# A change to a kernel

A Trainium2 kernel in raw Bass. Each change is traced through the code before it is run; then its result is given, and at the end why.

## The inputs

From the reference program:

~~~python
kernel_name = 'mk_gnn_preln_d2_gnn_r8_8e4a7e'
_drawn_inputs = setup_inputs
def setup_inputs(seed: int=0):
    np.random.seed(seed)
    _w = jnp.asarray
    def _rec_inputs():
        import jax
        import jax.numpy as jnp
        _gk = jax.random.key(seed)
        x = -0.0002117 + 1 * jax.random.normal(jax.random.fold_in(_gk, 1), (3125, 1024), jnp.float32)
        src = jax.random.randint(jax.random.fold_in(_gk, 2), (50000,), 0, 3125, jnp.int32)
        dst = jax.random.randint(jax.random.fold_in(_gk, 3), (50000,), 0, 3125, jnp.int32)
        _o = jnp.argsort(dst, stable=True)
        src = src[_o]
        dst = dst[_o]
        return (x, src, dst)
    x, src, dst = _rec_inputs()
    def _L0_gnn_setup():
        import jax, jax.numpy as jnp
        import numpy as np
        N = 3125
        E = 50000
        H = 4
        C = 256
        D_IN = 1024
        NEG_SLOPE = 0.2
        key = jax.random.key(seed)
        k1, k2, k3, k4, k5, k6 = jax.random.split(key, 6)
        x = jax.random.normal(k1, (N, D_IN), dtype=jnp.float32)
        edge_index = jax.random.randint(k2, (2, E), 0, N, dtype=jnp.int64)
        scale = 1.0 / np.sqrt(D_IN)
        W = jax.random.normal(k3, (D_IN, H * C), dtype=jnp.float32) * scale
        att_src = jax.random.normal(k4, (H, C), dtype=jnp.float32) * 0.1
        att_dst = jax.random.normal(k5, (H, C), dtype=jnp.float32) * 0.1
        bias = jax.random.normal(k6, (H * C,), dtype=jnp.float32) * 0.01
        return {'x': x, 'edge_index': edge_index, 'W': W, 'att_src': att_src, 'att_dst': att_dst, 'bias': bias}
    _L0_gnn_all = _L0_gnn_setup()
    _L0_gnn_in = {k: v for k, v in _L0_gnn_all.items() if k in ('W', 'att_src', 'att_dst', 'bias')}
    del _L0_gnn_all
    def _L1_gnn_setup():
        import jax, jax.numpy as jnp
        import numpy as np
        NEG_SLOPE = 0.1
        EPS = 1e-05
        key = jax.random.key(seed)
        k1, k2, k3, k4, k5 = jax.random.split(key, 5)
        N, E, DIN, DOUT = (1250, 20000, 1024, 1024)
        x = jax.random.normal(k1, (N, DIN), dtype=jnp.float32)
        W = jax.random.normal(k2, (DIN, DOUT), dtype=jnp.float32) * 0.02
        a = jax.random.normal(k3, (1, 2 * DOUT), dtype=jnp.float32) * 0.02
        src = jax.random.randint(k4, (E,), 0, N, dtype=jnp.int64)
        dst = jax.random.randint(k5, (E,), 0, N, dtype=jnp.int64)
        return {'x': x, 'W': W, 'a': a, 'src': src, 'dst': dst}
    _L1_gnn_all = _L1_gnn_setup()
    _L1_gnn_in = {k: v for k, v in _L1_gnn_all.items() if k in ('W', 'a')}
    del _L1_gnn_all
    return {'x': x, 'src': src, 'dst': dst, 'L0_gnn_W': _L0_gnn_in['W'], 'L0_gnn_att_src': _L0_gnn_in['att_src'], 'L0_gnn_att_dst': _L0_gnn_in['att_dst'], 'L0_gnn_bias': _L0_gnn_in['bias'], 'L1_gnn_W': _L1_gnn_in['W'], 'L1_gnn_a': _L1_gnn_in['a']}
def setup_inputs(seed=0):
    import zlib
    import numpy as np
    out = dict(_drawn_inputs(seed))
    spreads = {}
    factors = {'L0_gnn_bias': 7.729, 'L1_gnn_a': 4.539}
    for name, (base, spread) in spreads.items():
        noise = np.random.default_rng([zlib.crc32(name.encode()), seed]).standard_normal(out[name].shape)
        drawn = base * np.exp(spread * noise) if base else spread * noise
        out[name] = jnp.asarray(drawn.astype(out[name].dtype))
    for name, factor in factors.items():
        out[name] = (out[name] * factor).astype(out[name].dtype)
    return out
~~~

## The kernel

This version passes the check below. Parts that the changes do not touch are left out, as marked.

~~~python
from contextlib import ExitStack
import concourse.bass as bass
from concourse import mybir
F32 = mybir.dt.float32
F32R = mybir.dt.float32r
BF16 = mybir.dt.bfloat16
F16 = mybir.dt.float16
U32 = mybir.dt.uint32
I32 = mybir.dt.int32
ALU = mybir.AluOpType
ACT = mybir.ActivationFunctionType
AX_X = mybir.AxisListType.X
P = 128
N = 3125
D = 1024
H = 4
C = D // H
# ... lines 18 to 23 left out
TILES = -(-N // P)
NP = TILES * P
TAIL = N - (TILES - 1) * P
KC = D // P
HALF = 512
# ... lines 29 to 31 left out
GW = GT * P
# ... lines 33 to 39 left out
NWP = TILES * QW
RC = 5
OWN = RC - 1
# ... lines 43 to 51 left out
BLK = 392
EJ = 4
EQ = BLK // EJ
EPAD = BLK * P
CHUNKS = 28
CW = EPAD // CHUNKS
CB = BLK // CHUNKS
# ... lines 59 to 63 left out
RUN = P // RUNS
# ... lines 65 to 80 left out
    def then(ins, sem):
        seen[sem.name] = seen.get(sem.name, 0) + 1
        ins.then_inc(sem, 1)
        eng.wait_ge(sem, seen[sem.name])
    return then
def build(nc, x, src, dst, w0, att_src, att_dst, bias, w1, a1, out):
# ... lines 87 to 97 left out
    with ExitStack() as ctx:
        ident = ctx.enter_context(nc.sbuf_tensor("ident", [P, P], F32))
        flag = ctx.enter_context(nc.sbuf_tensor("flag", [1, 1], I32))
        with ExitStack() as sparse:
            def sb(name, shape, dt=F32):
                return sparse.enter_context(nc.sbuf_tensor(name, shape, dt))
# ... lines 104 to 131 left out
def lists_and_project(nc, x, src, dst, w0, att_src, att_dst, w1, a1, pack_d, last_d, win_d, va_d, list_d,
                      table0, ident, found, found_last, shift, idx0, idx0_last, idx0_first, idx0_last_first, loc0,
                      loc0_last, a_src, a_dst, iota, nid, near16):
    LEN = EJ * P
    AHEAD = 3
# ... lines 137 to 140 left out
    with ExitStack() as ctx:
        ctx.enter_context(nc.cleanup_on_exit())
        def sb(name, shape, dt=F32):
            return ctx.enter_context(nc.sbuf_tensor(name, shape, dt))
        def sem(name):
            return nc.alloc_semaphore("p_" + name)
        with ExitStack() as early:
# ... lines 148 to 155 left out
            sw_f = eb("sw_f", [EQ, LEN])
            pay_f = eb("pay_f", [EQ, LEN])
        w_low = sb("w0_low", [P, KC, D], F32R)
        w_high = sb("w0_high", [P, KC, D], F32R)
# ... lines 160 to 164 left out
        hT_high = [sb(f"hT_high{k}", [P, KC, P], F32R) for k in range(2)]
        hT_low = [sb("hT_low0", [P, KC, P], F32R)]
        with ExitStack() as early:
# ... lines 168 to 173 stand in the diff
        var = [sb(f"var_l0_{k}", [P, 1]) for k in range(2)]
        std = [sb(f"std_l0_{k}", [P, 1]) for k in range(2)]
        rstd = [sb(f"rstd_l0_{k}", [P, 1]) for k in range(2)]
        nbias = [sb(f"nbias_l0_{k}", [P, 1]) for k in range(2)]
        eps = sb("eps", [P, 1])
        tail_pack = sb("tail_pack", [TAIL_ROWS // 2, 2 * PULL], I32)
# ... lines 180 to 188 stand in the diff
        sign = sb("sign", [P, 1])
        region0 = sb("region0", [P, 1])
# ... lines 191 to 198 left out
        ones16 = sb("ones16", [P, 1], F16)
        wid = sb("wid", [P, 1])
# ... lines 201 to 211 left out
        sw_T = sb("sw_T", [P, BLK], I32)
        pay_T = sb("pay_T", [P, BLK], I32)
        field_T = sb("field_T", [P, BLK], I32)
        win_T = sb("win_T", [P, BLK], F16)
# ... lines 216 to 231 left out
        nought = ctx.enter_context(nc.psum_tensor("nought", [P, HALF], F32))
        mm = ctx.enter_context(nc.psum_tensor("mm", [P, D], F32))
        small = ctx.enter_context(nc.psum_tensor("small", [P, HALF], F32))
        tp = [ctx.enter_context(nc.psum_tensor(f"tp{k}", [P, HALF], F32)) for k in range(2)]
        aux = [ctx.enter_context(nc.psum_tensor(f"aux{k}", [P, HALF], F32)) for k in range(2)]
        w_in = [sem(f"w_in{k}") for k in range(KC)]
        w_rounded = sem("w_rounded")
        w_split = sem("w_split")
# ... lines 240 to 245 left out
        va0_kept = sem("va0_kept")
# ... lines 247 to 255 left out
        h_used = sem("h_used")
        hT_done = sem("hT_done")
# ... lines 258 to 263 stand in the diff
        row_out = [sem(f"row_out{k}") for k in range(2)]
        pads_set = sem("pads_set")
# ... lines 266 to 278 left out
        parts_ready = sem("parts_ready")
        parts_turned = sem("parts_turned")
        parts_kept = sem("parts_kept")
# ... lines 282 to 291 left out
        chunk_in = [sem(f"chunk_in{k}") for k in range(AHEAD)]
        chunk_used = sem("chunk_used")
        scanned = sem("scanned")
        placed_done = sem("placed_done")
        ranked = sem("ranked")
# ... lines 297 to 310 left out
        near, inside, valid, idx_f = (lines[:, k * CAP:(k + 1) * CAP] for k in range(4))
        field = lines[:, 4 * CAP:5 * CAP].bitcast(I32)
# ... lines 313 to 319 stand in the diff
            own = next(g for g in (chunks_of(i) for i in range(-1, TILES)) if c in g)
            return own[0], own[-1] + 1
        def packed_at(c):
            n = c - group(c)[0]
            return aux[1][0:NWP, 2 * n * SPAN:2 * (n + 1) * SPAN]
        @block.sync
        def _(sp):
            def in_blocks(line, j, size=EQ):
                return line[j * EQ * P:(j * EQ + size) * P].rearrange("(q i) -> q i", i=P)
# ... lines 329 to 334 left out
            def load_chunk(c):
                if c == 0:
                    sp.wait_ge(win_out, 16 * EJ)
                if c >= AHEAD:
                    sp.wait_ge(chunk_used, c - AHEAD + 1)
                sp.dma_start(chunk[c % AHEAD][:, :], win_d[0:1, c * CW:(c + 1) * CW].to_broadcast([NWP, CW]))\
                    .then_inc(chunk_in[c % AHEAD], 16)
            load(0)
            sp.wait_ge(pads_set, 2)
            for e_sb, e_in in ((d_i, dst), (s_i, src)):
# ... lines 345 to 347 left out
                sp.dma_start(e_sb[0:whole, (EJ - 1) * P:LEN], in_blocks(e_in, EJ - 1, whole)).then_inc(edges_in, 16)
# ... lines 349 to 371 left out
            sp.wait_ge(last_out, 16 * EJ)
# ... lines 373 to 393 left out
        def _(pool):
            pool.memset(d_i[:, :], PAD_NODE).then_inc(pads_set, 1)
            pool.memset(s_i[:, :], PAD_NODE).then_inc(pads_set, 1)
            pool.memset(ident[:, :], 0.0).then_inc(ident_zero, 1)
# ... lines 398 to 417 left out
            def split_scores(i):
                k = i % 2
                parts16 = row[k][:, D + H:ROW0].bitcast(BF16).rearrange("p (h j) -> p h j", j=PARTS)
                pool.wait_ge(scores_kept, 2 * i + 2)
# ... lines 422 to 431 left out
            pool.wait_ge(pack_out, 16 * (EJ + 1))
            for j in range(1 + RUNS):
                cols = slice(OWN * P + (j - 1) * RUN, OWN * P + j * RUN) if j else slice(0, OWN * P)
# ... lines 435 to 446 left out
        def _(act):
# ... lines 448 to 468 left out
            def keep_transposed(i, k):
                act.wait_ge(h_used, 2 * i + k + 1)
                if i >= 2:
                    act.wait_ge(scored, i - 1)
                act.activation(hT_high[i % 2][:, k * half:(k + 1) * half, :].rearrange("p k n -> p (k n)"), tp[k][:, :],
                               ACT.Copy).then_inc(hT_done, 1)
            def keep_turned_w(c):
                for k in range(2):
# ... lines 477 to 479 left out
                    act.activation(wT[k][:, :], tp[k][:, :], ACT.Copy).then_inc(wT_kept, 1)
            def round_w(c):
                act.wait_ge(w_in[c], 16)
                if c == half:
                    act.wait_ge(last_done, 1)
                    act.wait_ge(pack_out, 16 * (EJ + 1))
                    act.wait_ge(win_done, 1)
                    act.wait_ge(parts_turned, 2)
                act.activation(w_high[:, c, :], w_sb[:, c, :], ACT.Copy).then_inc(w_rounded, 1)
            def keep_xp(i):
                k = i % 2
                act.wait_ge(mm_done, i + 1)
# ... lines 492 to 497 stand in the diff
                act.dma_start(rows(table0, i), row[i % 2][:, :]).then_inc(row_out[i % 2], 16)
# ... lines 499 to 501 left out
            keep_transposed(0, 0)
# ... lines 503 to 532 stand in the diff
                        .then_inc(list_kept, 1)
                    act.activation(loc0[:, :, :].rearrange("p c w -> p (c w)"), aux[1][:, 0:RC * NWP], ACT.Copy)\
                        .then_inc(list_kept, 1)
            act.wait_ge(va_turned, 1)
            act.activation(att_rows[:, :], aux[0][0:2 * KC, 0:P], ACT.Copy).then_inc(va_kept, 1)
# ... lines 538 to 541 left out
        def _(pe):
            def transpose_h(i, k):
# ... lines 544 to 549 left out
                for n in range(half):
                    c = k * half + n
                    last = pe.transpose(tp[k][:, n * P:(n + 1) * P], ht[i % 2][:, c * P:(c + 1) * P], ident[:, :])
                last.then_inc(h_used, 1)
            def multiply(i, part):
                k = i % 2
                pe.wait_ge(hT_done, 2 * i + part + 1)
# ... lines 557 to 585 stand in the diff
                          start=c == 0, stop=False, skip_group_check=True)
                last = pe.matmul(scores[:, 0:2 * H], hT_low[k][:, c, :], va0[:, c, 0, :], start=False, stop=c == KC - 1,
                                 skip_group_check=True)
                if c == KC - 1:
                    last.then_inc(scored, 1)
            def turn_w(c, k):
# ... lines 592 to 598 left out
                for n in range(half):
                    b = k * half + n
                    last = pe.transpose(tp[k][:, n * P:(n + 1) * P], w_sb[:, c, b * P:(b + 1) * P],
                                        ident[:, :])
                last.then_inc(wT_turned, 1)
            def apply_att(c, k):
                pe.wait_ge(wT_kept, 2 * c + k + 1)
                by_head = va_sums.rearrange("p (k j h) -> p k h j", k=KC, j=2)
                for n in range(half):
                    b = k * half + n
# ... lines 609 to 614 stand in the diff
                first, _ = group(c)
                if first >= 1:
# ... lines 617 to 623 stand in the diff
                chunks = chunks_of(i - 3)
                count = len(chunks) * CB
# ... lines 626 to 637 left out
            def turn_lists(ranks, runs):
# ... lines 639 to 641 left out
                for n, (lists, shared) in enumerate(((idx_f, idx_f[:, OWN * P:CAP]), (near, from_back[:, :]))):
                    for c in range(RC):
                        last = pe.transpose(aux[n][:, c * NWP:(c + 1) * NWP],
                                            lists[:, c * P:(c + 1) * P] if c < OWN else shared, ident[0:NWP, 0:NWP])
                    last.then_inc(list_turned, 1)
                pe.wait_ge(list_kept, 2)
            pe.wait_ge(ident_set, 1)
            transpose_h(0, 0)
# ... lines 650 to 660 stand in the diff
            pe.wait_ge(att_kept, 1)
            for c in range(KC):
                for k in range(2):
# ... lines 664 to 675 stand in the diff
                for c in chunks_of(i - 1):
                    add_ranks(c)
# ... lines 678 to 681 left out
            pe.transpose(aux[0][0:2 * KC, 0:P], va[:, :], ident[:, :]).then_inc(va_turned, 1)
        @block.vector
        def _(dve):
# ... lines 685 to 694 left out
            def split_h(i, k):
                dve.wait_ge(hT_done, 2 * i + k + 1)
                part = slice(k * half, (k + 1) * half)
                dve.tensor_tensor(hT_low[i % 2][:, part, :].rearrange("p k n -> p (k n)"), tp[k][:, :],
                                  hT_high[i % 2][:, part, :].bitcast(F32).rearrange("p k n -> p (k n)"),
                                  ALU.subtract).then_inc(low_done, 1)
            def split_w(c):
                dve.wait_ge(w_rounded, c + 1)
                dve.wait_ge(wT_turned, 2 * c + 2)
                dve.tensor_tensor(w_low[:, c, :], w_sb[:, c, :], w_high[:, c, :].bitcast(F32),
                                  ALU.subtract).then_inc(w_split, 1)
            def split_va():
                dve.wait_ge(va0_kept, 1)
# ... lines 708 to 715 stand in the diff
            def split_edges():
                dve.wait_ge(edges_in, 160)
                then(dve.tensor_scalar(part_i[0][:, :], d_i[:, :], 5, None, ALU.logical_shift_right), part_done)
                dve.tensor_copy(last16[:, :, :].rearrange("q j r -> q (j r)"),
                                part_i[0][:, :].rearrange("q (r i) -> q r i", i=PULL)[:, :, PULL - 1])\
                    .then_inc(last_done, 1)
                then(dve.tensor_scalar(part_i[1][:, :], s_i[:, :], 5, None, ALU.logical_shift_right), part_done)
                dve.tensor_copy(win16[:, :], part_i[1][:, :]).then_inc(win_done, 1)
                dve.scalar_tensor_tensor(out=pack[:, :], in0=d_i[:, :], scalar=float(PAD_NODE + 1), in1=s_i[:, :],
                                         op0=ALU.mult, op1=ALU.add).then_inc(pack_done, 1)
                then(dve.tensor_scalar(part_i[2][:, :], s_i[:, :], PAIR - 1, None, ALU.bitwise_and), part_done)
                dve.tensor_copy(sw_f[:, :], part_i[1][:, :]).then_inc(parts_ready, 1)
                dve.scalar_tensor_tensor(out=pay_f[:, :], in0=d_i[:, :], scalar=2.0 * PAIR, in1=part_i[2][:, :],
                                         op0=ALU.mult, op1=ALU.add).then_inc(parts_ready, 1)
# ... lines 730 to 770 left out
            def fields():
                dve.wait_ge(parts_kept, 3)
                then(dve.tensor_scalar(field_T[:, :], pay_T[:, :], 10, None, ALU.logical_shift_right), field_math)
                then(dve.tensor_scalar(high_T[:, :], field_T[:, :], -1.0, float(FIELD - 1), ALU.mult, ALU.add),
                     field_math)
                then(dve.tensor_scalar(field_T[:, :], pay_T[:, :], FIELD - 1, None, ALU.bitwise_and), field_math)
                then(dve.tensor_scalar(low_T[:, :], field_T[:, :], -1.0, float(FIELD - 1), ALU.mult, ALU.add),
                     field_math)
                then(dve.tensor_scalar(field_T[:, :], sw_T[:, :], 1, None, ALU.bitwise_and), field_math)
                then(dve.tensor_scalar(way[:, :], field_T[:, :], -2.0, 1.0, ALU.mult, ALU.add), field_math)
                then(dve.tensor_scalar(way0[:, :], field_T[:, :], float(SPAN + 1), -1.0, ALU.mult, ALU.add),
# ... lines 782 to 802 stand in the diff
                first, end = group(c)
                cols = slice(c * CB, (c + 1) * CB)
                def along(line, n):
                    return line.rearrange("p (b o) -> p b o", o=1).to_broadcast([P, CB, n])
                def across(line, n):
                    return line.rearrange("p (a n) -> p a n", a=1).to_broadcast([P, CB, n])
# ... lines 809 to 812 left out
                dve.wait_ge(ranked, end)
# ... lines 814 to 854 left out
            then(dve.scalar_tensor_tensor(out=region0[:, :], in0=wid[:, :], scalar=float(REGION), in1=region0[:, :],
# ... lines 856 to 859 left out
            then(dve.tensor_copy(spots[:, :], iota[:, 0:SPAN]), consts)
            then(dve.tensor_scalar(shift[:, :], shift[:, :], float(WIN), None, ALU.mult), consts)
# ... lines 862 to 870 stand in the diff
            first_rows()
            for c in range(half, KC):
                split_w(c)
            split_va()
            fields()
# ... lines 876 to 894 stand in the diff
                if VA_STEP <= i and i - VA_STEP < KC:
                    score_w1(i - VA_STEP)
            keep_scores(TILES - 1)
            for c in chunks_of(TILES - 3):
                keep_run(c)
            merge_shared()
def attend(nc, x, bias, va_d, list_d, table0, table1, x1_d, al_d, ident,
# ... lines 902 to 905 left out
    with ExitStack() as ctx:
        ctx.enter_context(nc.cleanup_on_exit())
        def sb(name, shape, dt=F32):
            return ctx.enter_context(nc.sbuf_tensor(name, shape, dt))
        def sem(name):
            return nc.alloc_semaphore("a_" + name)
# ... lines 912 to 954 left out
        small = ctx.enter_context(nc.psum_tensor("small0", [P, HALF], F32))
# ... lines 956 to 999 left out
        scored = sem("scored1")
# ... lines 1001 to 1031 left out
        def _(sp):
            def load_rows(t):
                if t == TILES - 1:
                    sp.wait_ge(ring_free, RC * (TILES - 2) + 1)
                elif t >= 1:
                    sp.wait_ge(scored, 2 * t)
# ... lines 1038 to 1060 left out
            sp.dma_start(va_bc[:, :, :].rearrange("p j n -> p (j n)"),
                         flat(va_d).rearrange("(o n) -> o n", o=1).to_broadcast([P, 2 * D])).then_inc(consts_in, 16)
# ... lines 1063 to 1107 left out
        def _(act):
            def keep_scores(t, c):
                n = WIN * (QW if c < OWN else QP)
                act.wait_ge(turned_done, RC * t + c + 1)
                act.activation(score_T[0:n, c, :], turned[0:n, 0:P], ACT.Copy).then_inc(turned_kept, 1)
# ... lines 1113 to 1125 left out
            def normalise(t):
                act.wait_ge(norm_done, t + 1)
                if t >= 1:
                    act.wait_ge(row_out, 16 * t)
                    act.wait_ge(scored, 2 * t)
# ... lines 1131 to 1153 left out
            act.activation(own[0:TILES, 0:P], turned[0:TILES, 0:P], ACT.Copy).then_inc(al_kept, 1)
        @block.tensor
        def _(pe):
# ... lines 1157 to 1266 left out
            pe.wait_ge(scored, 2 * TILES)
            pe.wait_ge(turned_kept, RC * TILES)
            pe.transpose(turned[0:TILES, 0:P], al[:, :], ident[:, :]).then_inc(al_turned, 1)
        @block.vector
        def _(dve):
# ... lines 1272 to 1280 left out
            def find_members(t):
# ... lines 1282 to 1284 left out
                dve.tensor_scalar(member[:, :], absent[:, :], 0.0, None, ALU.is_equal).then_inc(member_done, 1)
            def mark(t):
# ... lines 1287 to 1289 left out
                dve.tensor_tensor(onehot[:, 0:OWN, :].rearrange("p c (q n) -> p c q n", q=QW),
# ... lines 1291 to 1293 left out
                                  .to_broadcast([P, OWN, QW, WIN]), ALU.is_equal).then_inc(onehot_done, 1)
                dve.tensor_tensor(onehot[:, OWN, :].rearrange("p (k n) -> p k n", k=QP),
                                  iota[:, :].rearrange("p (a n) -> p a n", a=1).to_broadcast([P, QP, PAIR]),
                                  loc0_last[:, QP * t:QP * t + QP].rearrange("p (k o) -> p k o", o=1)
                                  .to_broadcast([P, QP, PAIR]), ALU.is_equal).then_inc(onehot_done, 1)
# ... lines 1299 to 1326 left out
            def weigh(t):
                dve.wait_ge(onehot_done, 2 * t + 2)
                dve.wait_ge(e_done, t + 1)
                for c in range(RC):
# ... lines 1331 to 1333 left out
                    dve.tensor_tensor(weight[:, c, :].rearrange("p (q h n) -> p q h n", q=q, h=H),
                                      e[:, blocks(c), :].rearrange("p q (h o) -> p q h o", o=1).to_broadcast([P, q, H, n]),
                                      onehot[:, c, :].rearrange("p (q o n) -> p q o n", q=q, o=1)
                                      .to_broadcast([P, q, H, n]), ALU.mult).then_inc(weighed, 1)
# ... lines 1338 to 1345 left out
            def add_own(t):
# ... lines 1347 to 1351 left out
                for h in range(H):
                    cols = slice(h * C, (h + 1) * C)
# ... lines 1354 to 1356 left out
            def divide(t):
                for h in range(H):
                    cols = slice(h * C, (h + 1) * C)
# ... lines 1360 to 1414 left out
            dve.tensor_scalar(q_mask[:, 0:QW, :], q_iota[:, :, :], q_of[:, 0:1], None, ALU.is_equal).then_inc(consts, 1)
# ... lines 1416 to 1430 left out
            dve.tensor_copy(ident16[:, :], ident[:, :]).then_inc(consts, 1)
# ... lines 1432 to 1479 left out
def collect(nc, w1, table1, x1_d, al_d, ident, idx1, idx1_first, loc1, iota, out):
    RING = 5
    LASTS = 2
    AHEAD = 2
    EVEN = TAIL // 16 * 16
    with ExitStack() as ctx:
        ctx.enter_context(nc.cleanup_on_exit())
        def sb(name, shape, dt=F32):
            return ctx.enter_context(nc.sbuf_tensor(name, shape, dt))
        def sem(name):
            return nc.alloc_semaphore("c_" + name)
        ring = sb("ring1", [P, RING, QW, ROW])
        ring_last = sb("ring1_last", [P, LASTS, QP, ROW])
        w_high = sb("w1_high", [P, KC, D], F32R)
        w_low = sb("w1_low", [P, KC, D], F32R)
# ... lines 1495 to 1503 left out
        hT_high = sb("hT1_high", [P, KC, P], F32R)
        hT_low = sb("hT1_low", [P, KC, P], F32R)
# ... lines 1506 to 1511 left out
        mm = ctx.enter_context(nc.psum_tensor("mm_l1", [P, D], F32))
# ... lines 1513 to 1515 left out
        w_split = sem("w1_split")
# ... lines 1517 to 1562 left out
        def _(sp):
            def load_al(t):
                if t >= 2:
                    sp.wait_ge(added, RC * (t - 1))
                sp.dma_start(neg_al[t % 2][:, :], al_d[t:t + 1, :].to_broadcast([P, P])).then_inc(al_in[t % 2], 16)
            load_al(0)
            load_al(1)
            for c in range(KC):
                k = c % len(landing)
                if c >= len(landing):
                    sp.wait_ge(w_split, c - len(landing) + 1)
# ... lines 1574 to 1645 left out
        def _(pe):
# ... lines 1647 to 1673 left out
            def multiply(t, chunks):
                for c in chunks:
                    if c % half == 0:
                        pe.wait_ge(high_done, 2 * t + c // half + 1)
                        pe.wait_ge(low_done, 2 * t + c // half + 1)
                    if c == 0 and t >= 1:
                        pe.wait_ge(above_done, t)
                    if t == 0:
                        pe.wait_ge(w_split, KC)
                    for f in range(2):
                        cols = slice(f * HALF, (f + 1) * HALF)
                        pe.matmul(mm[:, cols], hT_high[:, c, :], w_high[:, c, cols], start=c == 0, stop=False)
                        pe.matmul(mm[:, cols], hT_high[:, c, :], w_low[:, c, cols], start=False, stop=False)
                        last = pe.matmul(mm[:, cols], hT_low[:, c, :], w_high[:, c, cols],
                                         start=False, stop=c == KC - 1)
                if chunks[-1] == KC - 1:
                    last.then_inc(projected, 1)
# ... lines 1691 to 1812 left out
def dense_project(nc, x, src, dst, w0, att_src, att_dst, table2, arow_d, ident, xp, a_src, a_dst, key):
    ctx = ExitStack()
    with ctx:
        def sb(name, shape, dt=F32):
            return ctx.enter_context(nc.sbuf_tensor("d_" + name, shape, dt))
        def sem(name):
            return ctx.enter_context(nc.semaphore("d_" + name))
# ... lines 1820 to 1838 left out
        mm = [ctx.enter_context(nc.psum_tensor(f"d_mm{k}", [P, D], F32)) for k in range(2)]
# ... lines 1840 to 1853 left out
        mm_done = sem("mm_done")
        xp_copied = sem("xp_copied")
        scored = sem("scored")
        scores_kept = sem("scores_kept")
# ... lines 1858 to 1896 left out
        def _(act):
# ... lines 1898 to 1904 left out
            def keep_transposed(i, k):
                act.wait_ge(h_used, i + 3)
                act.wait_ge(mm_done, i + 1)
                act.activation(hT[k][:, :, :].rearrange("p k n -> p (k n)"), tp[:, :], ACT.Copy)\
                    .then_inc(hT_done, 1)
            def keep_xp(i, k):
                act.wait_ge(scores_kept, 2 * i + 2)
                act.activation(xp[:, i, :, 0:C], mm[k][:, :].rearrange("p (h c) -> p h c", h=H), ACT.Copy)\
                    .then_inc(xp_copied, 1)
# ... lines 1914 to 1939 left out
        def _(dve):
# ... lines 1941 to 1956 left out
            def score(i, k):
                dve.wait_ge(mm_done, i + 3)
                for h in range(H):
                    for j in range(2):
                        dve.tensor_tensor_reduce(out=prod[:, :], in0=mm[k][:, h * C:(h + 1) * C],
                                                 in1=att_bc[:, j, h * C:(h + 1) * C], scale=1.0, scalar=0.0,
                                                 op0=ALU.mult, op1=ALU.add, accum_out=asd[k][:, j, h:h + 1])\
                            .then_inc(scored, 1)
                        dve.wait_ge(scored, i * (2 * H) + 2 * h + j + 1)
                dve.tensor_copy(a_src[:, bass.ds(i * H, H)], asd[k][:, 0, :]).then_inc(scores_kept, 1)
                dve.tensor_copy(a_dst[:, bass.ds(i * H, H)], asd[k][:, 1, :]).then_inc(scores_kept, 1)
# ... lines 1968 to 2012 left out
def dense_edges(nc, table, counts, ident, key):
    with ExitStack() as ctx:
        def sb(name, shape, dt=F32):
            return ctx.enter_context(nc.sbuf_tensor("d_" + name, shape, dt))
        def sem(name):
            return ctx.enter_context(nc.semaphore("d_" + name))
        zeros = sb("zeros", [P, NP])
        below = sb("below", [P, P])
        col = sb("col", [P, 1])
# ... lines 2022 to 2104 left out
def dense_attend(nc, table2, arow_d, trow_d, agg_d, ident, xp, a_src, a_dst):
    CW = 400
# ... lines 2107 to 2124 left out
    with ctx:
        def sb(name, shape, dt=F32):
            return ctx.enter_context(nc.sbuf_tensor("d_" + name, shape, dt))
        def sem(name):
            return ctx.enter_context(nc.semaphore("d_" + name))
# ... lines 2130 to 2319 left out
        def _(dve):
# ... lines 2321 to 2335 left out
            def finish_terms(g):
                mine = bass.ds(g * (GT * H), GT * H)
                done = [0]
                def then(ins):
                    ins.then_inc(t_math, 1)
                    done[0] += 1
                    dve.wait_ge(t_math, g * TM + done[0])
# ... lines 2343 to 2358 left out
            def score(g, n):
                h, s = divmod(n, TILES)
                dve.wait_ge(v_used, g * STEPS + n + 1)
                if s == 0:
                    dve.wait_ge(t12_in[h % 2], (g * (H // 2) + h // 2 + 1) * 16)
                dve.scalar_tensor_tensor(out=v[n % VS][:, :], in0=t12[h % 2][:, 0, :],
                                         scalar=steep[:, s * H + h:s * H + h + 1], in1=t12[h % 2][:, 1, :],
                                         op0=ALU.add, op1=ALU.max).then_inc(raw_done, 1)
# ... lines 2367 to 2414 left out
def dense_finish(nc, x, bias, w1, a1, agg_d, x1_d, alrow_d, low_d, ident, h2, al, ar):
    HC = KC // 2
    ctx = ExitStack()
    with ctx:
        def sb(name, shape, dt=F32):
            return ctx.enter_context(nc.sbuf_tensor("d_" + name, shape, dt))
        def sem(name):
            return ctx.enter_context(nc.semaphore("d_" + name))
        w_high = sb("w1_high", [P, KC, D], F32R)
        w_low = sb("w1_low", [P, KC, D], F32R)
# ... lines 2425 to 2429 left out
        hT_high = sb("h1T_high", [P, KC, P], F32R)
        hT_low = sb("h1T_low", [P, KC, P], F32R)
# ... lines 2432 to 2442 left out
        mm = [ctx.enter_context(nc.psum_tensor(f"d_mmb{k}", [P, D], F32)) for k in range(2)]
# ... lines 2444 to 2447 left out
        w_split = sem("w1_split")
# ... lines 2449 to 2467 left out
        scored = sem("scored1")
        scores_kept = sem("scores1_kept")
# ... lines 2470 to 2571 left out
        def _(dve):
# ... lines 2573 to 2597 left out
            def split_half(i, k, a):
                dve.wait_ge(hT_rounded, 2 * i + a + 1)
                cols = slice(a * HC, (a + 1) * HC)
# ... lines 2601 to 2604 left out
            def score(i, k, first=False):
                dve.wait_ge(h2_copied, i + 1)
                if not first:
                    dve.wait_ge(low_out, i * 16)
                for j in range(2):
                    if j == 1:
                        dve.wait_ge(scored, i * 2 + j)
                    dve.tensor_tensor_reduce(out=low[:, :], in0=mm[k][:, :], in1=a_bc[:, j, :], scale=1.0,
                                             scalar=0.0, op0=ALU.mult, op1=ALU.add,
                                             accum_out=alr[k][:, j:j + 1]).then_inc(scored, 1)
                dve.wait_ge(scored, i * 2 + 2)
                dve.tensor_tensor(low[:, :], mm[k][:, :], h2[:, bass.ds(i * D, D)].bitcast(F32), ALU.subtract)\
                    .then_inc(low_done, 1)
                dve.tensor_copy(al[:, bass.ds(i, 1)], alr[k][:, 0:1]).then_inc(scores_kept, 1)
                dve.tensor_copy(ar[:, bass.ds(i, 1)], alr[k][:, 1:2]).then_inc(scores_kept, 1)
                dve.wait_ge(scores_kept, 2 * i + 2)
# ... lines 2621 to 2654 left out
        def _(pe):
# ... lines 2656 to 2661 left out
            def project_half(i, k, a):
# ... lines 2663 to 2665 left out
                for c in range(a * HC, (a + 1) * HC):
                    for f in range(2):
                        cols = slice(f * HALF, (f + 1) * HALF)
# ... lines 2669 to 2687 left out
def dense_collect(nc, table2, alrow_d, x1_d, low_d, ident, h2, ar, out):
    STEPS = 2 * TILES
    WS = 5
# ... lines 2691 to 2697 left out
        def sb(name, shape, dt=F32):
            return ctx.enter_context(nc.sbuf_tensor("d_" + name, shape, dt))
        def sem(name):
            return ctx.enter_context(nc.semaphore("d_" + name))
# ... lines 2702 to 2706 left out
        w_high = [sb(f"w_high{k}", [P, GW], F32R) for k in range(WS)]
        w_low = [sb(f"w_low{k}", [P, GW], F32R) for k in range(WS)]
        h2_low = [sb(f"h2_low{k}", [P, HALF], F32R) for k in range(WS)]
        raw = [sb(f"raw{k}", [P, GW]) for k in range(2)]
# ... lines 2711 to 2847 left out
            def score(g, n):
                dt = n % TILES
                cols = bass.ds(g * GW, GW)
                dve.wait_ge(masked, g * STEPS + n + 1)
                dve.scalar_tensor_tensor(out=raw[n % 2][:, :], in0=neg_al[:, cols], scalar=steep_ar[:, dt:dt + 1],
                                         in1=neg_flat[:, cols], op0=ALU.add, op1=ALU.min).then_inc(raw_done, 1)
# ... lines 2854 to 2978 left out
~~~

## The check

Each version is built for the chip and then run in the instruction-level simulator with its race detector on. The run must end, and the outputs must be finite and agree with the reference within bounds. A version can fail by a data race, a semaphore race, a deadlock, NaN or inf, wrong values, a read of memory that it has not written, or a refusal by the build. The simulator fills memory that was never written with NaN and refuses most reads of bytes that still belong to an earlier tile.

## Change 1, to the kernel above

~~~diff
--- before.py
+++ after.py
@@ -168,6 +168,7 @@
             wT = [early.enter_context(nc.sbuf_tensor(f"wT{k}", [P, HALF], F32)) for k in range(2)]
         hT_low.append(sb("hT_low1", [P, KC, P], F32R))
         row = [sb(f"row_l0_{k}", [P, ROW0]) for k in range(2)]
+        raw = [sb(f"raw{k}", [P, 4 * H]) for k in range(2)]
         rest = sb("rest", [P, 2, H])
         unread = sb("unread", [P, D], BF16)
         shift_m = [sb(f"shift_m{k}", [P, 1]) for k in range(2)]
@@ -180,9 +181,9 @@
         last16 = sb("last16", [EQ, EJ, P // PULL], BF16)
         win16 = sb("win16", [EQ, LEN], BF16)
         chunk = [sb(f"chunk{k}", [NWP, CW], BF16) for k in range(AHEAD)]
-        mine = [sb(f"mine{k}", [NWP, CW], F16) for k in range(2)]
+        mine = sb("mine", [NWP, CW], F16)
         running = sb("running", [NWP, CW], F16)
-        placed = [sb(f"placed{k}", [NWP, CW], F16) for k in range(2)]
+        placed = [sb(f"placed{k}", [NWP, CW], F16) for k in range(3)]
         bases = sb("bases", [NWP, CHUNKS + 1])
         starts = sb("starts", [NWP, CHUNKS], U32)
         full = sb("full", [NWP, 1])
@@ -258,6 +259,7 @@
         mm_done = sem("mm_done")
         xp_copied = sem("xp_copied")
         scored = sem("scored")
+        raw_kept = sem("raw_kept")
         scores_kept = sem("scores_kept")
         score_split = sem("score_split")
         rest_done = sem("rest_done")
@@ -313,7 +315,7 @@
         last_bc = lines[:, 0:EPAD // PULL // 2].bitcast(BF16)
         scores = small[:, 0:4 * H]
         att_spread = small[:, 4 * H:4 * H + 2 * KC]
-        va_sums = mm[:, 0:KC * 2 * H]
+        va_sums = small[:, 4 * H + 2 * KC:4 * H + 2 * KC + KC * 2 * H]
         def chunks_of(i):
             return [c for c in range(CHUNKS) if c * (TILES - 1) // CHUNKS - 1 == i]
         def group(c):
@@ -492,6 +494,11 @@
                 if i >= 2:
                     act.wait_ge(row_out[k], 16 * (i // 2))
                 act.activation(row[k][:, 0:D], mm[:, :], ACT.Copy).then_inc(xp_copied, 1)
+            def keep_raw(i):
+                act.wait_ge(scored, i + 1)
+                if i >= 2:
+                    act.wait_ge(scores_kept, 2 * (i - 1))
+                act.activation(raw[i % 2][:, :], scores, ACT.Copy).then_inc(raw_kept, 1)
             def store_row(i):
                 act.wait_ge(xp_copied, i + 1)
                 act.wait_ge(score_split, (1 + PARTS) * (i + 1))
@@ -503,30 +510,33 @@
             keep_transposed(0, 1)
             act.wait_ge(att_turned, 1)
             act.activation(att_cols[:, :, :].rearrange("p j b -> p (j b)"), att_spread, ACT.Copy).then_inc(att_kept, 1)
-            act.wait_ge(parts_turned, 2)
-            act.activation(sw_T[:, :], aux[0][:, 0:BLK], ACT.Copy).then_inc(parts_kept, 1)
-            act.activation(win_T[:, :], aux[0][:, 0:BLK], ACT.Copy).then_inc(parts_kept, 1)
-            act.activation(pay_T[:, :], aux[1][:, 0:BLK], ACT.Copy).then_inc(parts_kept, 1)
             for c in range(KC):
                 keep_turned_w(c)
                 round_w(c)
                 if c == half - 1:
                     statistics(1)
                     normalise(1)
+            act.wait_ge(parts_turned, 2)
+            act.activation(sw_T[:, :], aux[0][:, 0:BLK], ACT.Copy).then_inc(parts_kept, 1)
+            act.activation(win_T[:, :], aux[0][:, 0:BLK], ACT.Copy).then_inc(parts_kept, 1)
+            act.activation(pay_T[:, :], aux[1][:, 0:BLK], ACT.Copy).then_inc(parts_kept, 1)
             act.wait_ge(wT_used, 2 * KC)
             act.activation(va0[:, :, 0, :], va_sums.rearrange("p (k s) -> p k s", k=KC), ACT.Copy).then_inc(va0_kept, 1)
             for i in range(TILES):
+                if i == 0:
+                    keep_xp(i)
                 if i + 1 < TILES:
                     keep_transposed(i + 1, 0)
+                    keep_transposed(i + 1, 1)
+                if i == 0:
+                    keep_raw(i)
                 if i + 2 < TILES:
                     statistics(i + 2)
-                if i + 1 < TILES:
-                    keep_transposed(i + 1, 1)
-                if i + 2 < TILES:
                     normalise(i + 2)
                 if i >= 1:
+                    keep_xp(i)
+                    keep_raw(i)
                     store_row(i - 1)
-                keep_xp(i)
                 if i == LIST_STEP + 1:
                     act.wait_ge(list_turned, 2)
                     act.activation(idx0[:, :, :].rearrange("p c w -> p (c w)"), aux[0][:, 0:RC * NWP], ACT.Copy)\
@@ -557,29 +567,30 @@
                 pe.wait_ge(low_done, 2 * i + part + 1)
                 if i >= 1:
                     pe.wait_ge(xp_copied, i)
-                elif part == 0:
-                    pe.wait_ge(va0_kept, 2)
                 for n in range(half):
                     c = part * half + n
-                    if i == 0:
-                        pe.wait_ge(w_split, c + 1)
-                    for f in range(2):
-                        cols = slice(f * HALF, (f + 1) * HALF)
-                        pe.matmul(mm[:, cols], hT_high[k][:, c, :], w_high[:, c, cols], start=c == 0, stop=False)
-                        pe.matmul(mm[:, cols], hT_high[k][:, c, :], w_low[:, c, cols], start=False, stop=False)
-                        last = pe.matmul(mm[:, cols], hT_low[k][:, c, :], w_high[:, c, cols],
-                                         start=False, stop=c == KC - 1)
-                    if c == KC - 1:
-                        last.then_inc(mm_done, 1)
+                    multiply_chunk(i, c)
                     if part == 0:
                         pack_part(i, n)
                     else:
                         score(i, n)
                         score(i, c)
+            def multiply_chunk(i, c):
+                k = i % 2
+                if i == 0:
+                    pe.wait_ge(w_split, c + 1)
+                for f in range(2):
+                    cols = slice(f * HALF, (f + 1) * HALF)
+                    pe.matmul(mm[:, cols], hT_high[k][:, c, :], w_high[:, c, cols], start=c == 0, stop=False)
+                    pe.matmul(mm[:, cols], hT_high[k][:, c, :], w_low[:, c, cols], start=False, stop=False)
+                    last = pe.matmul(mm[:, cols], hT_low[k][:, c, :], w_high[:, c, cols],
+                                     start=False, stop=c == KC - 1)
+                if c == KC - 1:
+                    last.then_inc(mm_done, 1)
             def score(i, c):
                 k = i % 2
                 if c == 0 and i >= 1:
-                    pe.wait_ge(scores_kept, 2 * i)
+                    pe.wait_ge(raw_kept, i)
                 elif c == 0:
                     pe.wait_ge(va0_kept, 2)
                 pe.matmul(scores, hT_high[k][:, c, :], va0[:, c, :, :].rearrange("p k s -> p (k s)"),
@@ -609,6 +620,13 @@
                     last = pe.matmul(by_head[:, c, b // 2, :], wT[k][:, n * P:(n + 1) * P], att_cols[:, :, b],
                                      start=b % 2 == 0, stop=b % 2 == 1, skip_group_check=True)
                 last.then_inc(wT_used, 1)
+            def turn_parts():
+                pe.wait_ge(parts_ready, 2)
+                for k, part in enumerate((sw_f, pay_f)):
+                    for j in range(EJ):
+                        last = pe.transpose(aux[k][:, j * EQ:(j + 1) * EQ], part[:, j * P:(j + 1) * P],
+                                            ident[0:EQ, 0:EQ])
+                    last.then_inc(parts_turned, 1)
             def add_ranks(c):
                 pe.wait_ge(placed_done, c + 1)
                 pe.wait_ge(parts_kept, 3)
@@ -617,7 +635,7 @@
                     pe.wait_ge(spread_done, first)
                 for i in range(CB):
                     col = (c - first) * CB + i
-                    last = pe.matmul(aux[0][:, col:col + 1], placed[c % 2][:, i * P:(i + 1) * P], ones16[0:NWP, :],
+                    last = pe.matmul(aux[0][:, col:col + 1], placed[c % 3][:, i * P:(i + 1) * P], ones16[0:NWP, :],
                                      start=True, stop=True)
                 last.then_inc(ranked, 1)
             def pack_part(i, n):
@@ -650,11 +668,6 @@
             transpose_h(0, 1)
             pe.wait_ge(att_in, 32)
             pe.transpose(att_spread, att_rows[:, :], ident[0:2 * KC, 0:2 * KC]).then_inc(att_turned, 1)
-            pe.wait_ge(parts_ready, 2)
-            for k, part in enumerate((sw_f, pay_f)):
-                for j in range(EJ):
-                    last = pe.transpose(aux[k][:, j * EQ:(j + 1) * EQ], part[:, j * P:(j + 1) * P], ident[0:EQ, 0:EQ])
-                last.then_inc(parts_turned, 1)
             pe.wait_ge(consts, 1)
             turn_w(0, 0)
             turn_w(0, 1)
@@ -664,12 +677,19 @@
                     if c + 1 < KC:
                         turn_w(c + 1, k)
                     apply_att(c, k)
+                if c == 0:
+                    turn_parts()
+                multiply_chunk(0, c)
             for i in range(TILES):
                 for k in range(2):
                     if i + 1 < TILES:
                         transpose_h(i + 1, k)
-                for part in range(2):
-                    multiply(i, part)
+                if i == 0:
+                    for c in range(KC):
+                        score(0, c)
+                else:
+                    for part in range(2):
+                        multiply(i, part)
                 if i == LIST_STEP + 1:
                     turn_lists(1 + max(c for n in range(-1, i - 1) for c in chunks_of(n)),
                                1 + max(c for n in range(-1, i - 2) for c in chunks_of(n)))
@@ -708,8 +728,8 @@
                 dve.tensor_tensor(va0[:, :, 1, :], va_sums.rearrange("p (k s) -> p k s", k=KC),
                                   va0[:, :, 0, :].bitcast(F32), ALU.subtract).then_inc(va0_kept, 1)
             def keep_scores(i):
-                dve.wait_ge(scored, i + 1)
-                of_parts = scores.rearrange("p (k s) -> p s k", k=2)
+                dve.wait_ge(raw_kept, i + 1)
+                of_parts = raw[i % 2][:, :].rearrange("p (k s) -> p s k", k=2)
                 for j, to in enumerate((a_src, a_dst)):
                     dve.tensor_reduce(to[:, i, :], of_parts[:, j * H:(j + 1) * H, :], AX_X, ALU.add)\
                         .then_inc(scores_kept, 1)
@@ -782,21 +802,19 @@
                      field_math)
             def rank_chunk(c):
                 dve.wait_ge(chunk_in[c % AHEAD], 16 * (c // AHEAD + 1))
-                if c >= 2:
-                    dve.wait_ge(placed_done, c - 1)
-                then(dve.tensor_scalar(mine[c % 2][:, :], chunk[c % AHEAD][:, :], wid[0:NWP, :], None, ALU.is_equal),
-                     chunk_used)
                 if c >= 1:
                     dve.wait_ge(placed_done, c)
-                then(dve.tensor_tensor_scan(running[:, :], mine[c % 2][:, :], nought[0:NWP, 0:1].to_broadcast([NWP, CW]),
+                then(dve.tensor_scalar(mine[:, :], chunk[c % AHEAD][:, :], wid[0:NWP, :], None, ALU.is_equal),
+                     chunk_used)
+                then(dve.tensor_tensor_scan(running[:, :], mine[:, :], nought[0:NWP, 0:1].to_broadcast([NWP, CW]),
                                             0.0, ALU.add, ALU.max), scanned)
                 then(dve.scalar_tensor_tensor(out=bases[:, c + 1:c + 2], in0=running[:, CW - 1:CW],
                                               scalar=bases[:, c:c + 1], in1=full[:, :], op0=ALU.add, op1=ALU.min), scanned)
                 then(dve.scalar_tensor_tensor(out=starts[:, c:c + 1], in0=bases[:, c:c + 1], scalar=sign[0:NWP, :],
                                               in1=region0[0:NWP, :], op0=ALU.mult, op1=ALU.add), scanned)
-                if c >= 2:
-                    dve.wait_ge(ranked, c - 1)
-                dve.tensor_tensor(placed[c % 2][:, :], running[:, :], mine[c % 2][:, :], ALU.mult)\
+                if c >= 3:
+                    dve.wait_ge(ranked, c - 2)
+                dve.tensor_tensor(placed[c % 3][:, :], running[:, :], mine[:, :], ALU.mult)\
                     .then_inc(placed_done, 1)
             def spread_chunk(c):
                 k = c % 2
@@ -862,9 +880,9 @@
             then(dve.tensor_scalar(node0[:, :], wid[:, :], float(WIN), None, ALU.mult), consts)
             then(dve.tensor_scalar(nid_i[:, :], wid_i[:, :], WIN - 1, None, ALU.bitwise_and), consts)
             then(dve.tensor_copy(nid[:, :], nid_i[:, :]), consts)
-            split_edges()
             for k in range(2):
                 split_h(0, k)
+            split_edges()
             for c in range(half):
                 split_w(c)
             rescale(1)
@@ -876,19 +894,20 @@
             for c in chunks_of(-1):
                 rank_chunk(c)
             for i in range(TILES):
-                for c in chunks_of(i - 2):
-                    spread_chunk(c)
                 if i >= 1:
                     keep_scores(i - 1)
                 if i + 1 < TILES:
                     split_h(i + 1, 0)
+                    split_h(i + 1, 1)
+                for c in chunks_of(i)[0:1]:
+                    rank_chunk(c)
                 if i + 2 < TILES:
                     rescale(i + 2)
-                if i + 1 < TILES:
-                    split_h(i + 1, 1)
                 for c in chunks_of(i - 3):
                     keep_run(c)
-                for c in chunks_of(i):
+                for c in chunks_of(i - 2):
+                    spread_chunk(c)
+                for c in chunks_of(i)[1:]:
                     rank_chunk(c)
                 if i == LIST_STEP:
                     list_by_dst()
~~~

### Trace

1. Hunks in order.
- SBUF `raw[0..1]`, [P, 16] F32, placed after `row`.
- `mine` goes from two buffers to one; `placed` from two to three.
- New semaphore `raw_kept`.
- `va_sums` moves from `mm[:, 0:64]` to `small[:, 32:96]`.
- ACT: new `keep_raw`; the `parts_kept` copies move behind the `KC` loop; the tile loop is reordered.
- PE: `multiply_chunk` is split out, tile 0 is multiplied inside the attention loop, `score` waits on `raw_kept`, and `turn_parts` runs after `apply_att(0, 1)`.
- DVE: `keep_scores` reads `raw`; `rank_chunk` uses one `mine` and `placed[c % 3]`; `split_edges` follows `split_h(0, k)`; the tile loop is reordered.

2. Sizes. `CW` = 392*128/28 = 1792, so an F16 buffer is 3584 bytes; one leaves and one arrives. `raw` adds 128 bytes in all. `raw` matches `scores`, both 16 columns; ACT may read PSUM and DVE may read SBUF. The second `early` stack holds only `wT`, 2 x 2048 bytes, the size of `hT_low1`, so `raw` lands beyond it.

3. Does `va_sums` in `small` disturb its bank neighbours? Scores use columns 0:16, `att_spread` 16:32, `va_sums` 32:96, all in one 2 KiB bank. The Trainium skill's PSUM page says a starting matmul clears written bits over the whole bank in its quadrants. The groups are pairs `b % 2 == 0`, then `b % 2 == 1`, issued consecutively, so no open group is cleared. `att_spread` is read by ACT before `pe.wait_ge(att_kept, 1)`. After the pairs, ACT reads after `wT_used` 16, DVE reads after `va0_kept` 1, and `score(0, 0)` waits `va0_kept` 2. No collision and no lost sum.

4. Is `mm` free during the attention loop? Nothing printed uses it there now. Chunk 0 starts both banks and chunk 7 stops them. `apply_att` and the transposes in between write other banks. `keep_xp(0)` waits `mm_done` 1, and `multiply(1, 0)` waits `xp_copied` 1.

5. `multiply_chunk(0, 0)` has no printed wait on `hT_done` or `low_done`. Who orders its reads? It waits `w_split` 1, posted by `split_w(0)`, which follows both `split_h(0, k)` in the VectorE FIFO. In addition, `turn_w(0, k)` overwrites `tp[k]`, which `split_h(0, k)` reads. In the passing order the other waits before it on VectorE's signals, `parts_ready` and `consts`, were raised before `split_h`, so the left-out head of `turn_w` must itself order that read. Both `turn_w(0, k)` calls precede chunk 0. The inputs are complete; `hT_high` is an input of that same subtraction.

6. `sw_f` and `pay_f` are from a closed stack, so later weights cover their bytes. Formerly `wT_turned` 2 implied that PE had read them; now `split_w(0)` can run before `turn_parts`. Does `w_low` chunk 0 cover them? The layout lines 148 to 155 are left out. Evidence: `round_w` waits `last_done`, `pack_out`, `win_done`, `parts_turned` exactly at `c == half`, before writing `w_high[:, 4]`. The edge buffers `d_i`, `s_i`, three `part_i`, `pack`, `sw_f`, `pay_f` are 8 x 2048 = 16384 bytes, exactly `w_high[:, 4:8]`. If they lay in `w_low[:, 0:4]` instead, the early `split_w` calls would already overwrite `pack` without waiting for `pack_out`. The printed guard therefore points to the upper half of `w_high`, and it still waits `parts_turned` 2. `w_low` from chunk 4 onward follows `w_rounded` 5. The suspicion closes on that inference.

7. Startup cycle? PE: `turn_w(0..1)`, `apply_att(0)`, then `parts_ready` 2, fed by DVE `split_edges` after `split_h(0, k)`, which needs only ACT's `keep_transposed(0, k)`. Chunk 0 then waits `w_split` 1, which needs ACT `round_w(0)` and `wT_turned` 2, both ahead. Middle, c = 4: ACT `round_w(4)` needs `parts_turned` 2, already posted; DVE passes `rescale(1)` and `first_rows()`, then `split_w(4)`. The body of `first_rows` is left out; nothing printed ties it to PE. Last: `w_split` 8 needs `w_rounded` 8, issued before ACT's moved `parts_kept` copies. `fields` and `add_ranks` wait `parts_kept` 3, and no printed instruction overwrites `aux` before then.

8. `raw` hand-off. Tile 0: `scored` 1, `keep_raw(0)`, `raw_kept` 1, then `score(1, 0)` and `keep_scores(0)`. `keep_raw(2)` waits `scores_kept` 2, so raw[0] has been read. Tile 24: it waits 46, both reductions for tiles 0 to 22; `keep_scores(24)` waits `raw_kept` 25. Scores chunk order in part 1 is 0, 4, 1, 5, 2, 6, 3, 7: starts at 0, stops at 7.

9. ACT reorder. `keep_xp(i)` now precedes `store_row(i - 1)`. Is its `row_out` count reachable? i=2 needs 16 on row_out[0], from `store_row(0)` in trip 1; i=3 needs `store_row(1)` in trip 2. Both are earlier. `store_row(i - 1)` needs `keep_scores(i - 1)`, which needs `raw_kept` i from the previous trip. `normalise(i + 2)` precedes `keep_xp(i)` and needs `rescale(i + 2)`, tested next.

10. Chunks: `chunks_of(-1)` = 0, 1; trip 0 has 2, trip 1 has 3, trip 5 has 7 and 8; the last, 27, is trip 22. `rank_chunk(3)` waits `ranked` 1, so chunk 0 is read out of placed[0]; PE adds 0 and 1 in trip 0. In trip 6 chunk 9 waits `ranked` 7, through chunk 6; chunk 6 is in group 4, added in PE trip 5. That PE trip needs spreads of group 3, done in DVE trip 5. Thus ranking before `spread_chunk` makes no cycle. Chunk 27 waits 25, through chunk 24 (24*24//28 - 1 = 19), PE trip 20. Single `mine`: `placed_done` c proves the previous product has finished before overwrite, and each later read follows a `then` wait.

11. `keep_run` now precedes `spread_chunk`. Trip i keeps group i-3, packed in PE trip i, whose spreads were made in DVE trip i-1. PE multiplication i needs `xp_copied` i from ACT trip i-1, so it does not need the later spread of group i-2. `add_ranks` for group i-1 still waits `spread_done` first before rewriting `aux[0]`. Tile 0 skips `pack_part`, whose `chunks_of(-3)` is empty. The `pack_part` reuse waits are left out; their calls keep PE order for tiles 1 onward.

12. Transpose reuse: `keep_transposed(2, k)` waits `scored` 1, after the delayed `score(0, c)` has read hT_high[0]. `split_h(2, k)` follows through `hT_done`. `hT_low1` is written only after `h_used` 3, behind all `apply_att` reads of `wT`.

13. No fault is established. The riskiest access is the later read of `sw_f` and `pay_f`, closed by `act.wait_ge(parts_turned, 2)` at `c == half` with the inferred layout. Next is the tile 0 multiply, closed by the `tp` reuse in `turn_w` and by `w_split`. The forecast is a pass, with residual doubt on left-out layout and waits.

Verdict before the run: it passes the check (chance of passing: 77 in 100).

### Result

The version passed the check.

## Why change 1 passed

A near version deadlocked:

~~~text
DeadlockException: Deadlock detected!
simulate(): machine quiescent with 34 timeline(s) still parked — deadlock:
  core 0 I-137: parked on SemWait { wait: SyncWait { sync_type: semaphore, id: 126, ant_name: Some("p_h_done"), wait_mode: sem_ge_imm, wait_value: Some(9), wait_reg: None }, receive_overhead_ns: 0 }
  core 0 I-2454: parked on SemWait { wait: SyncWait { sync_type: semaphore, id: 174, ant_name: Some("p_spread_done"), wait_mode: sem_ge_imm, wait_value: Some(7), wait_reg: None }, receive_overhead_ns: 29 }
  core 0 I-347: parked on SemWait { wait: SyncWait { sync_type: semaphore, id: 176, ant_name: Some("p_runs_done"), wait_mode: sem_ge_imm, wait
~~~

From that version to this one (the hunks that bear on the fault; one other is left out):

~~~diff
--- before.py
+++ after.py
@@ -182,7 +182,7 @@
         win16 = sb("win16", [EQ, LEN], BF16)
         chunk = [sb(f"chunk{k}", [NWP, CW], BF16) for k in range(AHEAD)]
-        mine = [sb(f"mine{k}", [NWP, CW], F16) for k in range(2)]
+        mine = sb("mine", [NWP, CW], F16)
         running = sb("running", [NWP, CW], F16)
-        placed = [sb(f"placed{k}", [NWP, CW], F16) for k in range(2)]
+        placed = [sb(f"placed{k}", [NWP, CW], F16) for k in range(3)]
         bases = sb("bases", [NWP, CHUNKS + 1])
         starts = sb("starts", [NWP, CHUNKS], U32)
@@ -636,5 +636,5 @@
                 for i in range(CB):
                     col = (c - first) * CB + i
-                    last = pe.matmul(aux[0][:, col:col + 1], placed[c % 2][:, i * P:(i + 1) * P], ones16[0:NWP, :],
+                    last = pe.matmul(aux[0][:, col:col + 1], placed[c % 3][:, i * P:(i + 1) * P], ones16[0:NWP, :],
                                      start=True, stop=True)
                 last.then_inc(ranked, 1)
@@ -815,7 +813,7 @@
                 then(dve.scalar_tensor_tensor(out=starts[:, c:c + 1], in0=bases[:, c:c + 1], scalar=sign[0:NWP, :],
                                               in1=region0[0:NWP, :], op0=ALU.mult, op1=ALU.add), scanned)
-                if c >= 2:
-                    dve.wait_ge(ranked, c - 1)
-                dve.tensor_tensor(placed[c % 2][:, :], running[:, :], mine[c % 2][:, :], ALU.mult)\
+                if c >= 3:
+                    dve.wait_ge(ranked, c - 2)
+                dve.tensor_tensor(placed[c % 3][:, :], running[:, :], mine[:, :], ALU.mult)\
                     .then_inc(placed_done, 1)
             def spread_chunk(c):
~~~

The easiest place to break is the vector trip that ranks the first chunk of `chunks_of(i)` before `spread_chunk` for `chunks_of(i - 2)`. The code settles it through its wait counts.

`chunks_of(5)` is 7 and 8, `chunks_of(4)` is 6, and `chunks_of(6)` is 9. In the near version, with two `placed` buffers, `rank_chunk(9)` in vector trip 6 waits `ranked` 8, so chunk 7 must be added. `add_ranks(7)` runs in tensor trip 6 and waits `spread_done` 7, which needs chunk 6 spread. That spread stands later in vector trip 6, behind the blocked rank. This is a cycle, and the message prints exactly `p_spread_done` with `wait_value: Some(7)`. The `p_h_done` 9 and `p_runs_done` waits are likely downstream: `rescale(8)` and `keep_run` follow the blocked rank.

In this version, `dve.wait_ge(ranked, c - 2)` asks for 7, through chunk 6. Tensor trip 5 adds it after `spread_done` 6, which vector trip 5 supplies. The third buffer makes the looser wait safe: chunk 9 overwrites placed[0], last used by chunk 6. The single `mine` is held by `placed_done` c. The kernel before the change could keep the tighter wait because it spread before ranking any chunk of the trip.

On a chip. No chip run of this version is shown, and a pass in the simulator leaves that open.

The trace in hindsight. Step 10 decided it: "In trip 6 chunk 9 waits `ranked` 7, through chunk 6" recounts correctly, as does the chain through tensor trip 5 and the last chunk, 27.

Step 9 is false at one trip: "`normalise(i + 2)` precedes `keep_xp(i)`" does not hold at i = 0, where `keep_xp(0)` comes first. It also promises a test of `rescale(i + 2)` that step 10 never makes by name.

Step 6 rests on an inferred layout, step 5 on the left-out head of `turn_w`, step 7 on the unseen body of `first_rows`, and step 11 on the left-out waits of `pack_part`. The pass settles these for the simulator only. Step 13 named the `sw_f` and `pay_f` reads as riskiest, while the near version failed on the rank wait.

To carry over. When a producer is moved ahead of the step that frees its consumer, recount the buffer-reuse wait at trips following a doubled group; check that the count it demands needs nothing issued later on the same engine, and that the buffer depth matches the wait.
